# A change to a kernel

A Trainium2 kernel in Tile. Each change is traced through the code before it is run; then its result is given, and at the end why.

## The inputs

From the reference program:

~~~python
kernel_name = 'mk_conv_seq_d2_conv_nchw256_7e3a4a'
~~~

The reference program's inputs, by name, type and shape:

~~~text
x: float32 [2, 256, 64, 64]
L0_conv_mask: float32 [2, 1, 32, 32]
L0_conv_Wq: float32 [256, 256]
L0_conv_bq: float32 [256]
L0_conv_Wk: float32 [256, 256]
L0_conv_bk: float32 [256]
L0_conv_Wv: float32 [256, 256]
L0_conv_bv: float32 [256]
L0_conv_Wf: float32 [256, 512]
L0_conv_bf: float32 [256]
L1_conv_qkv_w: float32 [256, 768]
L1_conv_qkv_b: float32 [768]
L1_conv_out_w: float32 [256, 256]
L1_conv_out_b: float32 [256]
L1_conv_ca_w1: float32 [256, 64]
L1_conv_ca_b1: float32 [64]
L1_conv_ca_w2: float32 [64, 256]
L1_conv_ca_b2: float32 [256]
L1_conv_sa_w1: float32 [64, 4, 7, 7]
L1_conv_sa_b1: float32 [64]
L1_conv_bn1_g: float32 [64]
L1_conv_bn1_b: float32 [64]
L1_conv_bn1_m: float32 [64]
L1_conv_bn1_v: float32 [64]
L1_conv_sa_w2: float32 [256, 1, 7, 7]
L1_conv_sa_b2: float32 [256]
L1_conv_bn2_g: float32 [256]
L1_conv_bn2_b: float32 [256]
L1_conv_bn2_m: float32 [256]
L1_conv_bn2_v: float32 [256]
~~~

## The kernel

This version passes the check below.

~~~python
import math
from collections import deque
from contextlib import ExitStack
import concourse.bass as bass
import concourse.tile as tile
from concourse import mybir
from concourse.masks import make_identity
from concourse._compat import with_exitstack
F32 = mybir.dt.float32
I32 = mybir.dt.int32
AF = mybir.ActivationFunctionType
ALU = mybir.AluOpType
AX = mybir.AxisListType
PSUM = bass.MemoryType.PSUM
B, C, H, W = 2, 256, 64, 64
N = H * W
P = 128
KC = C // P
CH = 512
NCHUNK = N // CH
HEADS0, HD0 = 8, 32
NPAIR = HEADS0 // 2
HG = 4
NMB = N // P
PB = 4
NPIECE = NMB // PB
AHEAD = 2
HEADS1, HD1 = 4, 64
WS = 8
NW = W // WS
CR = 64
KS, PAD = 7, 3
WP = W + 2 * PAD
RB = 30
BLOCKS = ((0, 0, 24), (17, 24, 40), (34, 40, 64))
NG = C // 4
UG = 8
NU = NG // UG
UW = UG * KS
EPS = 1e-5
SCALE0 = 1.0 / math.sqrt(HD0)
SAFE = 60.0
@with_exitstack
def conv_seq_kernel(ctx: ExitStack, tc: tile.TileContext, a, out):
    nc = tc.nc
    const = ctx.enter_context(tc.tile_pool(name="const", bufs=1))
    dram = ctx.enter_context(tc.tile_pool(name="dram", bufs=1, space=bass.MemoryType.DRAM))
    ps = ctx.enter_context(tc.tile_pool(name="ps", bufs=3, space=PSUM))
    ps1 = ctx.enter_context(tc.tile_pool(name="ps1", bufs=2, space=PSUM))
    def psum2(name):
        return ps.tile([P, 2, CH], F32, tag="s", name=name)
    ident = const.tile([P, P], F32, name="ident")
    make_identity(nc, ident)
    ones = const.tile([P, P], F32, name="ones")
    nc.gpsimd.memset(ones, 1.0)
    headsum = const.tile([P, 32], F32, name="headsum")
    nc.gpsimd.memset(headsum, 0.0)
    for j in range(HG):
        nc.gpsimd.memset(headsum[32 * j : 32 * j + 32, j : j + 1], 1.0)
    def load(name, shape, src, eng, pool=const):
        t = pool.tile(shape, F32, name=name)
        eng.dma_start(t, src)
        return t
    xcs, ycs = [], []
    for u in range(2):
        t = const.tile([P, len(BLOCKS), UG, WP], F32, name=f"xc{u}")
        nc.gpsimd.memset(t, 0.0)
        nc.gpsimd.memset(t[0:1], 1.0)
        xcs.append(t)
        t = const.tile([P, 2, len(BLOCKS), WP], F32, name=f"yc{u}")
        nc.gpsimd.memset(t, 0.0)
        ycs.append(t)
    xo = const.tile([P, KC, WS, WP], F32, name="xo")
    nc.gpsimd.memset(xo, 0.0)
    pbd = []
    for u in range(2):
        t = const.tile([P, 8, P], F32, name=f"pbd{u}")
        nc.gpsimd.memset(t, 0.0)
        pbd.append(t)
    q_s = {
        (b, c): dram.tile([P, KC * CH], F32, name=f"qs_{b}_{c}")
        for b in range(B)
        for c in range(NCHUNK)
    }
    x_s = [dram.tile([H, C, WP], F32, name=f"xs_{b}") for b in range(B)]
    w1_s, w2_s = (dram.tile([NU, P, 32, UW], F32, name=f"w{i}s") for i in (1, 2))
    k_s, v_s = (
        {
            (b, g, p): dram.tile([P, PB * P], F32, name=f"{n}s_{b}_{g}_{p}")
            for b in range(B)
            for g in range(KC)
            for p in range(NPIECE)
        }
        for n in "kv"
    )
    nm = const.tile([P, B * NCHUNK], F32, name="nm")
    flag = const.tile([1, 1], I32, name="flag")
    with (
        tc.tile_pool(name="w0", bufs=1) as w0,
        tc.tile_pool(name="x0", bufs=3) as x0,
        tc.tile_pool(name="st0", bufs=2) as st0,
    ):
        def weight(n):
            return load(n, [P, KC, C], a[n].rearrange("(k p) o -> p k o", p=P), nc.scalar, w0)
        wq, wk, wv = weight("WqT"), weight("WkT"), weight("WvT")
        bias = {}
        for n in ("bq", "bk"):
            t = w0.tile([P, KC], F32, name=n)
            for g in range(KC):
                for j in range(HG):
                    h = HG * g + j
                    nc.scalar.dma_start(
                        t[32 * j : 32 * j + 32, g : g + 1], a[n][h % 2, :, h // 2 : h // 2 + 1]
                    )
            bias[n] = t
        for b in range(B):
            src = a["x"][b].rearrange("(k p) h w -> p k (h w)", p=P)
            for c in range(NCHUNK):
                x = x0.tile([P, KC, CH], F32, tag="x", name=f"x0_{b}_{c}")
                nc.sync.dma_start(x, src[:, :, c * CH : (c + 1) * CH])
                norms = ps1.tile([P, CH], F32, tag="av", name=f"nrm_{b}_{c}")
                for i, (n, w, eng) in enumerate((("q", wq, 0), ("k", wk, 1))):
                    s = psum2(f"{n}0_{b}_{c}")
                    for g in range(KC):
                        for kc in range(KC):
                            rhs = x[:, kc, :]
                            if n == "q":
                                rhs = rhs.rearrange("p (r w c) -> p w r c", r=WS, w=NW)
                            nc.tensor.matmul(
                                s[:, g, :],
                                w[:, kc, g * P : (g + 1) * P],
                                rhs,
                                start=(kc == 0),
                                stop=(kc == KC - 1),
                            )
                    t = st0.tile([P, KC, CH], F32, tag=n, name=f"{n}st_{b}_{c}")
                    sq = st0.tile([P, KC, CH], F32, tag="sq", name=f"{n}sq_{b}_{c}")
                    bt = bias["b" + n]
                    for g in range(KC):
                        nc.vector.tensor_scalar_add(t[:, g, :], s[:, g, :], bt[:, g : g + 1])
                        nc.scalar.activation(
                            sq[:, g, :], s[:, g, :], AF.Square, bias=bt[:, g : g + 1]
                        )
                    for g in range(KC):
                        r = 64 * i + 32 * g
                        nc.tensor.matmul(
                            norms[r : r + 32, :], headsum, sq[:, g, :], start=True, stop=True
                        )
                    if n == "q":
                        nc.sync.dma_start(q_s[b, c], t.rearrange("p g n -> p (g n)"))
                    else:
                        for g in range(KC):
                            nc.sync.dma_start(k_s[b, g, c], t[:, g, :])
                s = psum2(f"v0_{b}_{c}")
                sv = s.rearrange("p a (t o) -> p (a t) o", t=2)
                for m in range(4):
                    for kc in range(KC):
                        nc.tensor.matmul(
                            sv[:, m, :],
                            x[:, kc, m * P : (m + 1) * P],
                            wv[:, kc, :],
                            start=(kc == 0),
                            stop=(kc == KC - 1),
                        )
                v = st0.tile([P, KC, 4, P], F32, tag="v", name=f"vst_{b}_{c}")
                nc.scalar.copy(
                    v.rearrange("p g m d -> p m g d"),
                    sv.rearrange("p m (g d) -> p m g d", g=KC),
                )
                for g in range(KC):
                    nc.sync.dma_start(v_s[b, g, c], v[:, g].rearrange("p m d -> p (m d)"))
                i = b * NCHUNK + c
                nc.vector.tensor_reduce(nm[:, i : i + 1], norms, AX.X, ALU.max)
        top = w0.tile([P, 1], F32, name="top")
        nc.vector.tensor_reduce(top, nm, AX.X, ALU.max)
        row = psum2("toprow")
        nc.tensor.matmul(row[0:1, 0, 0:P], top, ident, start=True, stop=True)
        qk2 = w0.tile([1, 2], F32, name="qk2")
        nc.vector.tensor_reduce(
            qk2, row[0:1, 0, 0:P].rearrange("p (i r) -> p i r", i=2), AX.X, ALU.max
        )
        prod = w0.tile([1, 1], F32, name="prod")
        nc.vector.tensor_mul(prod, qk2[:, 0:1], qk2[:, 1:2])
        nc.vector.tensor_scalar(flag, prod, (SAFE / SCALE0) ** 2, None, ALU.is_le)
    wf = load("WfT", [P, 2 * KC, C], a["WfT"].rearrange("(k p) o -> p k o", p=P), nc.scalar)
    bv = load("bv", [P, KC], a["bv"], nc.scalar)
    bf = load("bf", [P, KC], a["bf"], nc.scalar)
    wqkv = load("qkv_w", [P, KC, 3 * C], a["qkv_w"].rearrange("(k p) o -> p k o", p=P), nc.scalar)
    bqkv = load("qkv_b", [P, 3 * KC], a["qkv_b"], nc.scalar)
    wo = load("out_w", [P, KC, C], a["out_w"].rearrange("(k p) o -> p k o", p=P), nc.scalar)
    bo = load("out_b", [P, KC], a["out_b"], nc.scalar)
    cw1 = load("ca_w1", [P, KC, CR], a["ca_w1"].rearrange("(k p) o -> p k o", p=P), nc.scalar)
    cb1 = load("ca_b1", [CR, 1], a["ca_b1"], nc.scalar)
    cw2 = load("ca_w2", [CR, C], a["ca_w2"], nc.scalar)
    cb2 = load("ca_b2", [P, KC], a["ca_b2"], nc.scalar)
    def batch_norm(name, t):
        g, beta, mean, var, cbias = (t[:, :, i] for i in range(5))
        sc, sh = (cwp.tile(list(g.shape), F32, name=name + i) for i in ("_sc", "_sh"))
        nc.vector.tensor_scalar_add(sc, var, EPS)
        nc.scalar.activation(sc, sc, AF.Sqrt)
        nc.vector.reciprocal(sc, sc)
        nc.vector.tensor_mul(sc, sc, g)
        nc.vector.tensor_sub(sh, cbias, mean)
        nc.vector.tensor_mul(sh, sh, sc)
        nc.vector.tensor_add(sh, sh, beta)
        return sc, sh
    cw = ExitStack()
    below = cw.enter_context(tc.tile_pool(name="below", bufs=1))
    below.tile([P, 25 * 1024], F32, name="room")
    cwp = cw.enter_context(tc.tile_pool(name="cw", bufs=1))
    rows = 32 + 4
    bn1 = cwp.tile([rows, NG, 5], F32, name="bn1")
    nc.gpsimd.dma_start(bn1, a["bn1"].rearrange("g s o -> (g s o)").partition_broadcast(rows))
    sc1, sh1 = batch_norm("bn1", bn1)
    raw1 = cwp.tile([rows, NG, KS], F32, name="raw1")
    m1 = cwp.tile([rows, NG, KS], F32, name="m1")
    nc.gpsimd.memset(m1, 0.0)
    src = a["sa_w1"].rearrange("(h g) k (y x) -> h k y g x", h=2, y=KS)
    for q in range(4):
        nc.gpsimd.dma_start(raw1[KS * q : KS * q + KS], src[q % 2, q // 2])
    nd = 4 * KS
    nc.vector.tensor_mul(
        m1[0:nd], raw1[0:nd], sc1[0:nd].unsqueeze(2).to_broadcast([nd, NG, KS])
    )
    nc.vector.tensor_copy(m1[32:33, :, PAD], sh1[32:33])
    hand = cwp.tile([1, NG, KS], F32, name="hand")
    nc.gpsimd.memset(hand, 0.0)
    nc.gpsimd.memset(hand[:, :, PAD : PAD + 1], 1.0)
    bn2 = cwp.tile([rows, 2, 16, 10], F32, name="bn2")
    nc.gpsimd.memset(bn2, 1.0)
    src = a["bn2"].rearrange("(h q j) s k -> h j q (s k)", h=2, j=4)
    for j in range(4):
        for h in range(2):
            nc.gpsimd.dma_start(
                bn2[KS * j : KS * j + KS, h], src[h, j].partition_broadcast(KS)
            )
            nc.gpsimd.dma_start(bn2[32 + j : 33 + j, h], src[h : h + 1, j])
    sc2, sh2 = batch_norm(
        "bn2", bn2.rearrange("p h q (s k) -> p (h q) s k", k=2)
    )
    raw2 = cwp.tile([rows, 16, 4, KS], F32, name="raw2")
    m2 = cwp.tile([rows, NU, 4, 2, KS], F32, name="m2")
    nc.gpsimd.memset(m2, 0.0)
    src = a["sa_w2"].rearrange("(h q j) k (y x) -> h k j y q x", h=2, j=4, y=KS)
    for i in range(4):
        for j in range(4):
            nc.gpsimd.dma_start(
                raw2[KS * j : KS * j + KS, :, i, :], src[i % 2, i // 2, j]
            )
    for i in range(4):
        h, k = i % 2, i // 2
        v = sc2.rearrange("p (h q) k -> p h q k", h=2)[:, h, :, k]
        nc.vector.tensor_mul(
            m2[0:nd, :, i],
            raw2[0:nd, :, i, :].rearrange("p (u q) x -> p u q x", q=2),
            v[0:nd].rearrange("p (u q) -> p u q", q=2).unsqueeze(3).to_broadcast(
                [nd, NU, 2, KS]
            ),
        )
        v = sh2.rearrange("p (h q) k -> p h q k", h=2)[:, h, :, k]
        nc.vector.tensor_copy(
            m2[32:36, :, i, :, PAD], v[32:36].rearrange("p (u q) -> p u q", q=2)
        )
    zero = cwp.tile([P, 32 * UW], F32, name="zero")
    nc.gpsimd.memset(zero, 0.0)
    for u in range(NU):
        for d in (w1_s, w2_s):
            nc.gpsimd.dma_start(d[u].rearrange("p m f -> p (m f)"), zero)
    r1_s = dram.tile([rows, NU, UW], F32, name="r1s")
    nc.gpsimd.dma_start(
        r1_s.rearrange("p u f -> p (u f)"), m1.rearrange("p g x -> p (g x)")
    )
    r2_s = dram.tile([rows, NU, UW], F32, name="r2s")
    nc.gpsimd.dma_start(
        r2_s.rearrange("p u f -> p (u f)"), m2.rearrange("p u i q x -> p (u i q x)")
    )
    h_s = dram.tile([1, NU, UW], F32, name="hs")
    nc.gpsimd.dma_start(
        h_s.rearrange("p u f -> p (u f)"), hand.rearrange("p g x -> p (g x)")
    )
    def spread(row, n):
        return row.rearrange("p u f -> u p f").to_broadcast([NU, n, UW])
    for d, m, sr, sq in ((w1_s, r1_s, 4, 1), (w2_s, r2_s, 1, 32)):
        band = d.rearrange("u p m f -> u (p m) f")
        for q in range(4):
            for dy in range(KS):
                r0, r1 = max(0, dy - PAD), min(RB, RB + dy - PAD)
                at0 = (sr * (1 + r0) + sq * q) * 32 + 1 + r0 - dy + PAD
                step = 32 * sr + 1
                nc.gpsimd.dma_start(
                    band[:, at0 : at0 + step * (r1 - r0 - 1) + 1 : step, :],
                    spread(m[KS * q + dy : KS * q + dy + 1], r1 - r0),
                )
            if d is w2_s or q == 0:
                at0 = 32 * sq * q
                nc.gpsimd.dma_start(
                    band[:, at0 + 1 : at0 + 1 + RB, :], spread(m[32 + q : 33 + q], RB)
                )
        if d is w1_s:
            nc.gpsimd.dma_start(band[:, 0:1, :], spread(h_s, 1))
    cw.close()
    nc.vector.tensor_scalar_mul(cb2, cb2, 0.5)
    s = psum2("bvf")
    for oc in range(KC):
        for kc in range(KC):
            nc.tensor.matmul(
                s[:, oc, 0:1],
                wf[:, KC + kc, oc * P : (oc + 1) * P],
                bv[:, kc : kc + 1],
                start=(kc == 0),
                stop=(kc == KC - 1),
            )
        nc.vector.tensor_add(bf[:, oc : oc + 1], s[:, oc, 0:1], bf[:, oc : oc + 1])
    for kc in range(KC):
        d = wf[:, kc, kc * P : (kc + 1) * P]
        nc.vector.tensor_sub(d, d, ident)
    def pipeline(arm, shifted, pools):
        kvp, qp, ep, fp, xpool, gp, wp, cp, wsp = pools
        slots = [
            (b, c, g, m)
            for b in range(B)
            for c in range(NCHUNK)
            for g in range(KC)
            for m in range(NMB)
        ]
        kts, vts, qts, xts, fts, mts = {}, {}, {}, {}, {}, {}
        es, acc, first = {}, {}, {}
        now = [0]
        later = deque()
        stages = deque()
        convs = deque()
        ahead = []
        def at(delay, action):
            later.append((now[0] + delay, action))
        def load_piece(n):
            if n * PB >= len(slots):
                return
            b, c, g, m = slots[n * PB]
            p = m // PB
            nm_ = f"{arm}_{b}_{c}_{g}_{p}"
            k = kvp.tile([P, PB * P], F32, tag="k", name=f"k{nm_}")
            nc.sync.dma_start(k, k_s[b, g, p])
            v = kvp.tile([P, PB, P], F32, tag="v", name=f"v{nm_}")
            nc.sync.dma_start(v, v_s[b, g, p].rearrange("p (m d) -> p m d", m=PB))
            kts[b, c, g, p], vts[b, c, g, p] = k, v
        def load_q(b, c):
            q = qp.tile([P, KC, CH], F32, tag="q", name=f"q{arm}_{b}_{c}")
            nc.sync.dma_start(q, q_s[b, c].rearrange("p (g n) -> p g n", g=KC))
            qts[b, c] = q
        def load_x(b, c):
            x = xpool.tile([P, KC, CH], F32, tag="x", name=f"x{arm}_{b}_{c}")
            src = a["x"][b].rearrange("(k p) h w -> p k (h w)", p=P)
            nc.sync.dma_start(x, src[:, :, c * CH : (c + 1) * CH])
            xts[b, c] = x
        def load_mask(b):
            h2 = H // 2
            mp = gp.tile([P, h2 + 2, h2 + 2], F32, tag="mp", name=f"mp{arm}_{b}")
            nc.sync.dma_start(mp[:, 1 : h2 + 1, 1 : h2 + 1], a["mask"][b].partition_broadcast(P))
            nc.gpsimd.tensor_copy(mp[:, 1 : h2 + 1, 0:1], mp[:, 1 : h2 + 1, 1:2])
            nc.gpsimd.tensor_copy(
                mp[:, 1 : h2 + 1, h2 + 1 : h2 + 2], mp[:, 1 : h2 + 1, h2 : h2 + 1]
            )
            nc.gpsimd.tensor_copy(mp[:, 0:1, :], mp[:, 1:2, :])
            nc.gpsimd.tensor_copy(mp[:, h2 + 1 : h2 + 2, :], mp[:, h2 : h2 + 1, :])
            mts[b] = mp
        def row_max(b, c, g):
            q = qts[b, c]
            mx = gp.tile([P, 4, HG, NCHUNK], F32, tag="mx", name=f"mx{arm}_{b}_{c}_{g}")
            for p in range(NPIECE):
                k = kvp.tile([P, PB * P], F32, tag="k", name=f"kx{arm}_{b}_{c}_{g}_{p}")
                nc.sync.dma_start(k, k_s[b, g, p])
                for nb in range(4):
                    for hh in range(2):
                        s = psum2(f"s1{arm}_{b}_{c}_{g}_{nb}_{p}_{hh}")
                        for h in range(2):
                            j = 2 * hh + h
                            r = slice(32 * j, 32 * j + 32)
                            nc.tensor.matmul(
                                s[:, h, :],
                                q[r, g, nb * P : (nb + 1) * P],
                                k[r, :],
                                start=True,
                                stop=True,
                            )
                        nc.vector.tensor_reduce(
                            mx[:, nb, 2 * hh : 2 * hh + 2, p], s, AX.X, ALU.max
                        )
            neg = gp.tile([P, 4, HG], F32, tag="neg", name=f"neg{arm}_{b}_{c}_{g}")
            nc.vector.tensor_reduce(neg, mx, AX.X, ALU.max, negate=True)
            rows = gp.tile([P, CH], F32, tag="rows", name=f"rows{arm}_{b}_{c}_{g}")
            for j in range(HG):
                s = psum2(f"sh{arm}_{b}_{c}_{g}_{j}")
                r = slice(32 * j, 32 * j + 1)
                for nb in range(4):
                    nc.tensor.matmul(
                        s[r, 0, nb * P : (nb + 1) * P],
                        neg[:, nb, j : j + 1],
                        ident,
                        start=True,
                        stop=True,
                    )
                nc.vector.tensor_copy(rows[r, :], s[r, 0, :])
            return rows
        shift = [None]
        def scores(i):
            b, c, g, m = slots[i]
            if shifted and m == 0:
                shift[0] = row_max(b, c, g)
            k, q = kts[b, c, g, m // PB], qts[b, c]
            cols = slice((m % PB) * P, (m % PB + 1) * P)
            tiles = [psum2(f"s{arm}_{i}_{hh}") for hh in range(2)]
            for j in range(HG):
                r = slice(32 * j, 32 * j + 32)
                o = tiles[j // 2][:, j % 2, :]
                nc.tensor.matmul(o, k[r, cols], q[r, g, :], start=True, stop=not shifted)
            if shifted:
                for j in range(HG):
                    r = slice(32 * j, 32 * j + 1)
                    o = tiles[j // 2][:, j % 2, :]
                    nc.tensor.matmul(o, ones[r, :], shift[0][r, :], start=False, stop=True)
            e = ep.tile([P, HG, CH], F32, tag="e", name=f"e{arm}_{i}")
            for hh in range(2):
                nc.scalar.activation(e[:, 2 * hh : 2 * hh + 2, :], tiles[hh], AF.Exp, scale=SCALE0)
            es[i] = e
        def products(i):
            b, c, g, m = slots[i]
            if m == 0:
                acc[0] = ps1.tile([P, CH], F32, tag="av", name=f"av{arm}_{i}")
                acc[1] = ep.tile([P, HG, CH], F32, tag="sum", name=f"sum{arm}_{i}", bufs=2)
            av, total = acc[0], acc[1]
            e, v = es[i], vts[b, c, g, m // PB]
            start, stop = m == 0, m == NMB - 1
            for j in range(HG):
                r = slice(32 * j, 32 * j + 32)
                nc.tensor.matmul(av[r, :], v[:, m % PB, r], e[:, j, :], start=start, stop=stop)
            if m > 0:
                nc.vector.tensor_add(total, first[0] if m == 1 else total, e)
            e = es.pop(i)
            if start:
                first[0] = e
            if stop:
                if g == 0:
                    fts[b, c] = fp.tile([P, KC, CH], F32, tag="f", name=f"f{arm}_{b}_{c}")
                f = fts[b, c]
                nc.scalar.copy(f[:, g, :], av)
                rd = fp.tile([P, CH], F32, tag="rd", name=f"rd{arm}_{i}")
                def denominators():
                    s = psum2(f"dn{arm}_{i}")
                    for j in range(HG):
                        r = slice(32 * j, 32 * j + 32)
                        nc.tensor.matmul(
                            s[r, 0, :], ones[:, 0:32], total[:, j, :], start=True, stop=True
                        )
                    nc.scalar.copy(rd, s[:, 0, :])
                def divide():
                    nc.vector.reciprocal(rd, rd)
                    nc.vector.tensor_mul(f[:, g, :], f[:, g, :], rd)
                at(2, denominators)
                at(3, divide)
        def mask(b, c):
            mp = mts[b]
            i0 = 4 * c + 1
            v = gp.tile([P, WS, H // 2 + 2], F32, tag="mv", name=f"mv{arm}_{b}_{c}")
            t = gp.tile([P, 2, WS, H // 2 + 2], F32, tag="mt", name=f"mt{arm}_{b}_{c}")
            t0 = t[:, 0, 0:4, :]
            nc.vector.tensor_scalar_mul(t0, mp[:, i0 : i0 + 4, :], 0.75)
            for o in range(2):
                nc.vector.scalar_tensor_tensor(
                    v[:, o : o + 7 : 2, :],
                    mp[:, i0 - 1 + 2 * o : i0 + 3 + 2 * o, :],
                    0.25,
                    t0,
                    ALU.mult,
                    ALU.add,
                )
            nc.vector.tensor_scalar_mul(t[:, 0], v, 0.75)
            nc.vector.tensor_scalar_mul(t[:, 1], v, 0.25)
            mc = gp.tile([P, CH], F32, tag="mc", name=f"mc{arm}_{b}_{c}")
            mw = mc.rearrange("p (w r c two) -> p two w r c", w=NW, r=WS, two=2)
            t4 = t.rearrange("p q r c -> p q c r")
            for o in range(2):
                for w in range(NW):
                    cc = slice(4 * w + 1, 4 * w + 5)
                    cn = slice(4 * w + 2 * o, 4 * w + 2 * o + 4)
                    nc.vector.tensor_add(
                        mw[:, o, w], t[:, 0, :, cc], t[:, 1, :, cn]
                    )
            return mc
        def stage(b, c):
            x, f = xts.pop((b, c)), fts.pop((b, c))
            if (b, c) == (B - 1, NCHUNK - 1):
                assert not convs
                ahead.append(convolve(b, conv_after[b, c]))
                next(ahead[0])
            tag = f"{arm}_{b}_{c}"
            mc = mask(b, c)
            yield
            s = psum2(f"hy{tag}")
            t = gp.tile([P, KC, CH], F32, tag="t", name=f"t{tag}")
            x1 = gp.tile([P, KC, CH], F32, tag="x1", name=f"x1{tag}")
            xw = [x[:, kc, :].rearrange("p (r w c) -> p w r c", r=WS, w=NW) for kc in range(KC)]
            for oc in range(KC):
                for kc in range(2 * KC):
                    nc.tensor.matmul(
                        s[:, oc, :],
                        wf[:, kc, oc * P : (oc + 1) * P],
                        xw[kc] if kc < KC else f[:, kc - KC, :],
                        start=(kc == 0),
                        stop=(kc == 2 * KC - 1),
                    )
            for oc in range(KC):
                nc.vector.scalar_tensor_tensor(
                    t[:, oc, :], s[:, oc, :], bf[:, oc : oc + 1], mc, ALU.add, ALU.mult
                )
                win = "p (w r c) -> p w r c"
                nc.vector.tensor_add(
                    x1[:, oc, :].rearrange(win, w=NW, r=WS),
                    t[:, oc, :].rearrange(win, w=NW, r=WS),
                    xw[oc],
                )
            nxt = (b, c + 1) if c + 1 < NCHUNK else (b + 1, 0)
            if nxt[0] < B:
                load_x(*nxt)
            yield
            s = psum2(f"ca1{tag}")
            for kc in range(KC):
                nc.tensor.matmul(
                    s[0:CR, 0, :], cw1[:, kc, :], x1[:, kc, :], start=(kc == 0), stop=(kc == KC - 1)
                )
            gt = gp.tile([CR, CH], F32, tag="g", name=f"g{tag}")
            nc.scalar.activation(gt, s[0:CR, 0, :], AF.Relu, bias=cb1)
            yield
            s = psum2(f"ca2{tag}")
            for oc in range(KC):
                nc.tensor.matmul(
                    s[:, oc, :], cw2[:, oc * P : (oc + 1) * P], gt, start=True, stop=True
                )
            t = gp.tile([P, KC, CH], F32, tag="t", name=f"sg{tag}")
            for oc in range(KC):
                nc.scalar.activation(
                    t[:, oc, :], s[:, oc, :], AF.Tanh, bias=cb2[:, oc : oc + 1], scale=0.5
                )
            nc.scalar.activation(t, t, AF.Copy, bias=0.5, scale=0.5)
            u = wp.tile([P, KC, CH], F32, tag="u", name=f"u{tag}")
            nc.vector.tensor_mul(u, x1, t)
            yield
            qk = wp.tile([P, 4, CH], F32, tag="qk", name=f"qk{tag}")
            for h in range(2):
                s = psum2(f"qk{tag}_{h}")
                for j in range(KC):
                    o = (2 * h + j) * P
                    for kc in range(KC):
                        nc.tensor.matmul(
                            s[:, j, :],
                            wqkv[:, kc, o : o + P],
                            u[:, kc, :],
                            start=(kc == 0),
                            stop=(kc == KC - 1),
                        )
                    n = 2 * h + j
                    nc.scalar.activation(
                        qk[:, n, :], s[:, j, :], AF.Identity, bias=bqkv[:, n : n + 1]
                    )
                yield
            v = wp.tile([P, 4, C], F32, tag="vw", name=f"vw{tag}")
            s = psum2(f"vw{tag}")
            sv = s.rearrange("p a (t o) -> p (a t) o", t=2)
            for t in range(4):
                for kc in range(KC):
                    nc.tensor.matmul(
                        sv[:, t, :],
                        u[:, kc, t * P : (t + 1) * P],
                        wqkv[:, kc, 2 * C : 3 * C],
                        start=(kc == 0),
                        stop=(kc == KC - 1),
                    )
            nc.scalar.copy(v, sv)
            yield
            s = psum2(f"sc{tag}")
            for hc in range(2):
                for t in range(4):
                    for w in range(2):
                        for h in range(2):
                            r = slice(64 * h, 64 * h + 64)
                            blk = 2 * t + hc
                            tok = slice(t * P + 64 * w, t * P + 64 * w + 64)
                            nc.tensor.matmul(
                                s[64 * w : 64 * w + 64, h, 64 * blk : 64 * blk + 64],
                                qk[r, hc, tok],
                                qk[r, 2 + hc, tok],
                                start=True,
                                stop=True,
                            )
            sb = s.rearrange("p u (n k) -> p (u n) k", k=64)
            mx = gp.tile([P, 16], F32, tag="mxw", name=f"mxw{tag}")
            nc.vector.tensor_reduce(mx, sb, AX.X, ALU.max)
            e = wp.tile([P, 16, 64], F32, tag="ew", name=f"ew{tag}")
            nc.vector.tensor_sub(e, sb, mx.unsqueeze(2).to_broadcast([P, 16, 64]))
            nc.scalar.activation(e, e, AF.Exp, scale=HD1**-0.5)
            yield
            rs = gp.tile([P, 16], F32, tag="rsw", name=f"rsw{tag}")
            nc.vector.tensor_reduce(rs, e, AX.X, ALU.add)
            nc.vector.reciprocal(rs, rs)
            for h in range(2):
                for w in range(2):
                    r = slice(64 * w, 64 * w + 64)
                    nc.vector.tensor_mul(
                        pbd[h][r, :, r],
                        e[r, 8 * h : 8 * h + 8, :],
                        rs[r, 8 * h : 8 * h + 8].unsqueeze(2).to_broadcast([64, 8, 64]),
                    )
            yield
            pt = wp.tile([P, 2, 8, P], F32, tag="qk", name=f"pt{tag}")
            for h in range(2):
                s = psum2(f"pt{tag}_{h}")
                st = s.rearrange("p a (n q) -> p (a n) q", q=P)
                for n in range(8):
                    nc.tensor.transpose(st[:, n, :], pbd[h][:, n, :], ident)
                nc.scalar.copy(pt[:, h], st)
                yield
            o = psum2(f"o{tag}")
            for hc in range(2):
                for t in range(4):
                    for h in range(2):
                        n = 2 * hc + h
                        nc.tensor.matmul(
                            o[64 * h : 64 * h + 64, hc, t * P : (t + 1) * P],
                            v[:, t, n * HD1 : (n + 1) * HD1],
                            pt[:, h, 2 * t + hc, :],
                            start=True,
                            stop=True,
                        )
            ot = wp.tile([P, KC, CH], F32, tag="ew", name=f"ot{tag}")
            for kc in range(KC):
                nc.scalar.activation(
                    ot[:, kc, :], o[:, kc, :], AF.Identity, bias=bqkv[:, 4 + kc : 5 + kc]
                )
            yield
            s = psum2(f"op{tag}")
            y = gp.tile([P, KC, CH], F32, tag="t", name=f"y{tag}")
            for oc in range(KC):
                for kc in range(KC):
                    nc.tensor.matmul(
                        s[:, oc, :],
                        wo[:, kc, oc * P : (oc + 1) * P],
                        ot[:, kc, :],
                        start=(kc == 0),
                        stop=(kc == KC - 1),
                    )
                nc.scalar.activation(y[:, oc, :], s[:, oc, :], AF.Identity, bias=bo[:, oc : oc + 1])
            yield
            for oc in range(KC):
                nc.vector.tensor_add(
                    xo[:, oc, :, PAD : PAD + W].rearrange("p r (w c) -> p w r c", c=WS),
                    y[:, oc, :].rearrange("p (w r c) -> p w r c", w=NW, r=WS),
                    u[:, oc, :].rearrange("p (w r c) -> p w r c", w=NW, r=WS),
                )
                nc.gpsimd.dma_start(
                    x_s[b][WS * c : WS * c + WS, oc * P : (oc + 1) * P, :].rearrange(
                        "r p w -> p r w"
                    ),
                    xo[:, oc],
                )
            if (b, c) in conv_after:
                convs.append(ahead.pop(0) if ahead else convolve(b, conv_after[b, c]))
        conv_after = {(b, NCHUNK - 1): (0, 1, 2) for b in range(B - 1)}
        conv_after[B - 1, 5] = (0, 1)
        conv_after[B - 1, NCHUNK - 1] = (2,)
        def convolve(b, blocks):
            nb = len(blocks)
            xs, w1s, w2s, ys = {}, {}, {}, {}
            dst = out[b].rearrange("(g i) r w -> i r g w", i=4)
            tag = f"{arm}_{b}_{blocks[0]}"
            def load_w(u):
                for ws, d, i in ((w1s, w1_s, 1), (w2s, w2_s, 2)):
                    t = wsp.tile([P, 32, UW], F32, tag="w", name=f"w{i}{tag}_{u}")
                    nc.sync.dma_start(t, d[u])
                    ws[u] = t
            def load_x(u):
                x = xs[u] = xcs[u % 2]
                for n, blk in enumerate(blocks):
                    r = BLOCKS[blk][0]
                    for q in range(4):
                        gs = slice(NG * q + UG * u, NG * q + UG * u + UG)
                        nc.sync.dma_start(x[4 + q : 4 + 4 * RB : 4, n], x_s[b][r : r + RB, gs, :])
            def conv1(u):
                if u >= NU:
                    return
                x, w = xs[u], w1s.pop(u).rearrange("p m (g d) -> p g d m", g=UG)
                s = psum2(f"c1{tag}_{u}")
                for q in range(2):
                    for d in range(KS):
                        for j in range(4):
                            nc.tensor.matmul(
                                s[32 * j : 32 * j + 32, q, 0 : nb * W],
                                w[:, 4 * q + j, d, :],
                                x[:, 0:nb, 4 * q + j, d : d + W],
                                start=(d == 0),
                                stop=(d == KS - 1),
                            )
                y = ys[u] = ycs[u % 2]
                nc.scalar.activation(
                    y[:, :, 0:nb, PAD : PAD + W],
                    s[:, :, 0 : nb * W].rearrange("p q (n x) -> p q n x", n=nb),
                    AF.Relu,
                )
            def conv2(u):
                y, w = ys.pop(u), w2s.pop(u).rearrange("p m (i q d) -> p q d (m i)", q=2, i=4)
                tiles = [psum2(f"c2{tag}_{u}_{hh}") for hh in range(2)]
                for q in range(2):
                    for d in range(KS):
                        for j in range(4):
                            r = slice(32 * j, 32 * j + 32)
                            nc.tensor.matmul(
                                tiles[j // 2][:, j % 2, q * nb * W : (q + 1) * nb * W],
                                w[r, q, d],
                                y[r, q, 0:nb, d : d + W],
                                start=(d == 0),
                                stop=(d == KS - 1),
                            )
                z = cp.tile([P, 2, 4, len(BLOCKS) * W], F32, tag="z", name=f"z{tag}_{u}")
                z = z[:, :, :, 0 : nb * W]
                for hh in range(2):
                    nc.scalar.activation(
                        z[:, :, 2 * hh : 2 * hh + 2, :],
                        tiles[hh][:, :, 0 : 2 * nb * W].rearrange("p j (q f) -> p q j f", q=2),
                        AF.Tanh,
                        scale=0.5,
                    )
                nc.scalar.activation(z, z, AF.Copy, bias=0.5, scale=0.5)
                return z
            def gate(u, z):
                x = xs.pop(u)
                z = z.rearrange("p q j (n x) -> p (q j) n x", n=nb)
                nc.vector.tensor_mul(
                    z, z, x[:, 0:nb, :, PAD : PAD + W].rearrange("p n g x -> p g n x")
                )
                for n, blk in enumerate(blocks):
                    x0, r0, r1 = BLOCKS[blk]
                    for i in range(4):
                        p0, p1 = (4 * (r + 1 - x0) + i for r in (r0, r1))
                        nc.gpsimd.dma_start(
                            dst[i, r0:r1, UG * u : UG * u + UG, :], z[p0 : p1 - 3 : 4, :, n, :]
                        )
            load_w(0)
            load_w(1)
            yield
            load_x(0)
            load_x(1)
            yield
            conv1(0)
            yield
            for u in range(NU):
                conv1(u + 1)
                yield
                z = conv2(u)
                yield
                gate(u, z)
                if u + 2 < NU:
                    load_w(u + 2)
                    load_x(u + 2)
                yield
        def run_convs():
            if convs and next(convs[0], convs) is convs:
                convs.popleft()
        def run_later():
            for _ in range(len(later)):
                due, action = later.popleft()
                if due <= now[0]:
                    action()
                else:
                    later.append((due, action))
        def run_stages():
            while stages:
                if next(stages[0], stages) is not stages:
                    return
                stages.popleft()
        load_q(0, 0)
        for n in range(AHEAD):
            load_piece(n)
        load_x(0, 0)
        load_mask(0)
        scores(0)
        for i, (b, c, g, m) in enumerate(slots):
            now[0] = i
            if m % PB == 0:
                load_piece(i // PB + AHEAD)
            if g == KC - 1 and m == 0:
                nxt = (b, c + 1) if c + 1 < NCHUNK else (b + 1, 0)
                if nxt[0] < B:
                    load_q(*nxt)
            if i + 1 < len(slots):
                scores(i + 1)
            products(i)
            if g == KC - 1 and m == NMB - 1:
                at(4, lambda b=b, c=c: stages.append(stage(b, c)))
                if c == NCHUNK - 1 and b + 1 < B:
                    at(32, lambda b=b: load_mask(b + 1))
            run_later()
            if i % 4 == 0:
                run_stages()
            if i % 4 == 2 or (i % 4 == 0 and (b, c) >= (B - 1, 6)):
                run_convs()
        while stages or convs or later:
            now[0] += 1
            run_later()
            run_stages()
            run_convs()
    def arm(name, shifted):
        with (
            tc.tile_pool(name=f"kv{name}", bufs=AHEAD + 1) as kvp,
            tc.tile_pool(name=f"q{name}", bufs=2) as qp,
            tc.tile_pool(name=f"e{name}", bufs=4) as ep,
            tc.tile_pool(name=f"f{name}", bufs=1) as fp,
            tc.tile_pool(name=f"x{name}", bufs=1) as xpool,
            tc.tile_pool(name=f"g{name}", bufs=1) as gp,
            tc.tile_pool(name=f"w{name}", bufs=1) as wp,
            tc.tile_pool(name=f"c{name}", bufs=2) as cp,
            tc.tile_pool(name=f"ws{name}", bufs=4) as wsp,
            tc.manual_schedule(),
        ):
            pipeline(name, shifted, (kvp, qp, ep, fp, xpool, gp, wp, cp, wsp))
    safe = nc.values_load(flag[0:1, 0:1], min_val=0, max_val=1)
    with tc.If(safe > 0) as cond:
        arm("a", False)
    with cond.Else():
        arm("b", True)
def _layout(inputs):
    import numpy as np
    t = {k: np.asarray(v) for k, v in inputs.items()}
    l0 = {k[len("L0_conv_") :]: v for k, v in t.items() if k.startswith("L0_conv_")}
    l1 = {k[len("L1_conv_") :]: v for k, v in t.items() if k.startswith("L1_conv_")}
    def cols(v):
        return v.reshape(-1, P).T
    def pairs(v):
        return v.reshape(NPAIR, 2, HD0).transpose(1, 2, 0)
    def shuffled(v):
        v = v.reshape((CR, 2, 2) + v.shape[1:])
        return np.moveaxis(v, (2, 0, 1), (0, 1, 2)).reshape((P, 2) + v.shape[3:])
    bn1 = np.stack([l1[n] for n in ("bn1_g", "bn1_b", "bn1_m", "bn1_v", "sa_b1")], 1)
    bn2 = np.stack([shuffled(l1[n]) for n in ("bn2_g", "bn2_b", "bn2_m", "bn2_v", "sa_b2")], 1)
    arrays = {
        "x": t["x"],
        "mask": l0["mask"][:, 0],
        "WqT": l0["Wq"].T,
        "WkT": l0["Wk"].T,
        "WvT": l0["Wv"].T,
        "WfT": l0["Wf"].T,
        "bq": pairs(l0["bq"]),
        "bk": pairs(l0["bk"]),
        "bv": cols(l0["bv"]),
        "bf": cols(l0["bf"]),
        "qkv_w": l1["qkv_w"],
        "qkv_b": cols(l1["qkv_b"]),
        "out_w": l1["out_w"],
        "out_b": cols(l1["out_b"]),
        "ca_w1": l1["ca_w1"],
        "ca_b1": l1["ca_b1"][:, None],
        "ca_w2": l1["ca_w2"],
        "ca_b2": cols(l1["ca_b2"]),
        "sa_w1": shuffled(l1["sa_w1"].reshape(C, KS * KS)),
        "sa_w2": shuffled(l1["sa_w2"].reshape(C, KS * KS)),
        "bn1": bn1[:, :, None],
        "bn2": bn2,
    }
    return {k: np.ascontiguousarray(v) for k, v in arrays.items()}
def kernel(**inputs):
    import concourse.bacc as bacc
    from concourse.bass_utils import run_bass_kernel_spmd
    arrays = _layout(inputs)
    nc = bacc.Bacc("TRN2", target_bir_lowering=False, num_devices=1)
    aps = {
        k: nc.dram_tensor(f"in_{k}_dram", v.shape, mybir.dt.from_np(v.dtype), kind="ExternalInput").ap()
        for k, v in arrays.items()
    }
    out = nc.dram_tensor("out_0_dram", (B, C, H, W), F32, kind="ExternalOutput").ap()
    with tile.TileContext(nc) as tc:
        conv_seq_kernel(tc, aps, out)
    r = run_bass_kernel_spmd(nc, [{f"in_{k}_dram": v for k, v in arrays.items()}], core_ids=[0])
    return r.results[0]["out_0_dram"]
~~~

## The check

Each version is built for the chip and then run in the instruction-level simulator with its race detector on. The run must end, and the outputs must be finite and agree with the reference within bounds. A version can fail by a data race, a semaphore race, a deadlock, NaN or inf, wrong values, a read of memory that it has not written, or a refusal by the build. The simulator fills memory that was never written with NaN and refuses most reads of bytes that still belong to an earlier tile. Tile gives a tile its slot at its first write; tiles of one tag take their slots in the order in which the code first writes them, while other ready work may be reordered; a deadlock over slots is found when the kernel is built. The race detector takes semaphore waits and drains, with what follows from them, as order. Queue order serves between TensorE's matmuls and transposes, except in the row-tile case below; on another engine it does not order a compute instruction's write after an earlier compute instruction's read, whatever the distance. It also counts as data races, when nothing orders them, two engines on one PSUM bank and 32-partition quadrant, reads included; two matmuls from different row tiles of one tiling mode into one bank and quadrant; and two Pool instructions in which different Q7 cores both read or both write the same 16 partitions, the cores being counted from each operand's start partition. A wait on an engine's compute instruction covers its earlier compute instructions. Most reads of SBUF or PSUM bytes last written under another tensor's name are refused, padding included.

## Change 1, to the kernel above

~~~diff
--- before.py
+++ after.py
@@ -118,8 +118,8 @@
             for c in range(NCHUNK):
                 x = x0.tile([P, KC, CH], F32, tag="x", name=f"x0_{b}_{c}")
                 nc.sync.dma_start(x, src[:, :, c * CH : (c + 1) * CH])
-                norms = ps1.tile([P, CH], F32, tag="av", name=f"nrm_{b}_{c}")
-                for i, (n, w, eng) in enumerate((("q", wq, 0), ("k", wk, 1))):
+                sqs = []
+                for n, w in (("q", wq), ("k", wk)):
                     s = psum2(f"{n}0_{b}_{c}")
                     for g in range(KC):
                         for kc in range(KC):
@@ -134,18 +134,14 @@
                                 stop=(kc == KC - 1),
                             )
                     t = st0.tile([P, KC, CH], F32, tag=n, name=f"{n}st_{b}_{c}")
-                    sq = st0.tile([P, KC, CH], F32, tag="sq", name=f"{n}sq_{b}_{c}")
+                    sq = st0.tile([P, KC, CH], F32, tag="sq", name=f"{n}sq_{b}_{c}", bufs=4)
                     bt = bias["b" + n]
                     for g in range(KC):
                         nc.vector.tensor_scalar_add(t[:, g, :], s[:, g, :], bt[:, g : g + 1])
                         nc.scalar.activation(
                             sq[:, g, :], s[:, g, :], AF.Square, bias=bt[:, g : g + 1]
                         )
-                    for g in range(KC):
-                        r = 64 * i + 32 * g
-                        nc.tensor.matmul(
-                            norms[r : r + 32, :], headsum, sq[:, g, :], start=True, stop=True
-                        )
+                    sqs += [sq[:, g, :] for g in range(KC)]
                     if n == "q":
                         nc.sync.dma_start(q_s[b, c], t.rearrange("p g n -> p (g n)"))
                     else:
@@ -162,6 +158,11 @@
                             start=(kc == 0),
                             stop=(kc == KC - 1),
                         )
+                norms = ps1.tile([P, CH], F32, tag="av", name=f"nrm_{b}_{c}")
+                for i, sq in enumerate(sqs):
+                    nc.tensor.matmul(
+                        norms[32 * i : 32 * i + 32, :], headsum, sq, start=True, stop=True
+                    )
                 v = st0.tile([P, KC, 4, P], F32, tag="v", name=f"vst_{b}_{c}")
                 nc.scalar.copy(
                     v.rearrange("p g m d -> p m g d"),
@@ -190,8 +191,11 @@
     wo = load("out_w", [P, KC, C], a["out_w"].rearrange("(k p) o -> p k o", p=P), nc.scalar)
     bo = load("out_b", [P, KC], a["out_b"], nc.scalar)
     cw1 = load("ca_w1", [P, KC, CR], a["ca_w1"].rearrange("(k p) o -> p k o", p=P), nc.scalar)
-    cb1 = load("ca_b1", [CR, 1], a["ca_b1"], nc.scalar)
-    cw2 = load("ca_w2", [CR, C], a["ca_w2"], nc.scalar)
+    cb1 = const.tile([P, 1], F32, name="ca_b1")
+    cw2 = const.tile([P, C], F32, name="ca_w2")
+    for h in range(2):
+        nc.scalar.dma_start(cb1[64 * h : 64 * h + 64], a["ca_b1"])
+        nc.scalar.dma_start(cw2[64 * h : 64 * h + 64], a["ca_w2"])
     cb2 = load("ca_b2", [P, KC], a["ca_b2"], nc.scalar)
     def batch_norm(name, t):
         g, beta, mean, var, cbias = (t[:, :, i] for i in range(5))
@@ -522,18 +526,30 @@
             if nxt[0] < B:
                 load_x(*nxt)
             yield
+            half = CH // 2
+            toks = [slice(half * h, half * h + half) for h in range(2)]
             s = psum2(f"ca1{tag}")
             for kc in range(KC):
+                for h in range(2):
+                    nc.tensor.matmul(
+                        s[64 * h : 64 * h + 64, 0, 0:half],
+                        cw1[:, kc, :],
+                        x1[:, kc, toks[h]],
+                        start=(kc == 0),
+                        stop=(kc == KC - 1),
+                    )
+            gt = gp.tile([P, half], F32, tag="g", name=f"g{tag}")
+            nc.scalar.activation(gt, s[:, 0, 0:half], AF.Relu, bias=cb1)
+            yield
+            s = psum2(f"ca2{tag}")
+            for oc, h in ((0, 0), (1, 1), (1, 0), (0, 1)):
+                r = slice(64 * h, 64 * h + 64)
                 nc.tensor.matmul(
-                    s[0:CR, 0, :], cw1[:, kc, :], x1[:, kc, :], start=(kc == 0), stop=(kc == KC - 1)
-                )
-            gt = gp.tile([CR, CH], F32, tag="g", name=f"g{tag}")
-            nc.scalar.activation(gt, s[0:CR, 0, :], AF.Relu, bias=cb1)
-            yield
-            s = psum2(f"ca2{tag}")
-            for oc in range(KC):
-                nc.tensor.matmul(
-                    s[:, oc, :], cw2[:, oc * P : (oc + 1) * P], gt, start=True, stop=True
+                    s[:, oc, toks[h]],
+                    cw2[r, oc * P : (oc + 1) * P],
+                    gt[r, :],
+                    start=True,
+                    stop=True,
                 )
             t = gp.tile([P, KC, CH], F32, tag="t", name=f"sg{tag}")
             for oc in range(KC):
~~~

### Trace

1. The diff, hunk by hunk.
- Hunk 1: the `norms` tile call leaves the top of the chunk loop; a Python list `sqs` is added; `i` and `eng` leave the q/k loop.
- Hunk 2: tag `sq` in `st0` gets `bufs=4`; the `headsum` matmuls are removed; the views `sq[:, g, :]` are collected.
- Hunk 3: `norms` (pool `ps1`, tag `av`) is allocated after the v matmuls; four matmuls write `norms[32*i : 32*i+32, :]`.
- Hunk 4: `cb1` becomes [128, 1] and `cw2` [128, 256], each filled by two DMAs at partitions 0 and 64.
- Hunk 5: ca1 writes `s[64h : 64h+64, 0, 0:256]`; `gt` (tag `g`) becomes [128, 256]; ca2 becomes four matmuls with K=64 into `s[:, oc, toks[h]]`.

2. Hunks 1 and 3, indices. Old row start `r = 64*i + 32*g`: q g0 at 0, q g1 at 32, k g0 at 64, k g1 at 96. `sqs` is ordered q g0, q g1, k g0, k g1, so `32*i` gives 0, 32, 64, 96. Identical. Does the reused name `i` corrupt the column of `nm`? `i = b * NCHUNK + c` is assigned after the new loop and before `tensor_reduce(nm[:, i : i + 1], norms, ...)`: 0 for (0,0), 8 for (1,0), 15 for (1,7). The column is right.

3. Hunk 3, PSUM. Each matmul has `headsum` [128, 32] stationary, so K=128, M=32, N=512: one bank, one quadrant each, `start=True, stop=True`. All four read from partition 0 over 128 rows, so they share one row tile and differ only in column tile; nothing accumulates. All 128 partitions and 512 columns are written before the reduce. Their TensorE neighbours are the v matmuls into the other tile `s`, also K=128. The removed matmuls carried the waits on the Square activations; the new ones read the same `sq` views and carry those waits again.

4. Hunk 2, slots. Can holding two `sq` tiles until after the v matmuls deadlock? Chunk 0 takes two of four slots, chunk 1 the other two, chunk 2 needs chunk 0's release, which follows chunk 0's `norms` matmuls. Those need an `av` slot (2 bufs), freed by the reduce of two chunks earlier, which depends on nothing later. The three `s` tiles per chunk (q, k, v; 3 bufs) are released by their own readers. No cycle forms. Space: `sq` grows from 2 × 4 KiB to 4 × 4 KiB per partition, in a phase whose scoped pools hold about 6 KiB (`w0`), 12 KiB (`x0`) and 40 KiB (`st0`), and which closes before the 100 KiB `room` tile.

5. Hunk 4. `a["ca_b1"]` is [64, 1] and `a["ca_w2"]` is [64, 256]; each destination slice spans 64 partitions with matching free size. Partitions 0..63 and 64..127 are disjoint and together cover both tiles under their own names before the first read. Bytes per partition stay 4 and 1024. `gt` shrinks from 2048 to 1024 bytes per partition.

6. Hunk 5, ca1. Order: (kc0,h0), (kc0,h1), (kc1,h0), (kc1,h1), all in bank 0 of `s`, columns 0:256. Does the second `start=True` wipe the first group's bits? The Trainium skill, PSUM — Partial Sum Buffer, states that a first matmul clears written-bits over the bank only on the quadrants it writes, and that groups in different quadrants are independent. h0 writes partitions 0..63 (quadrants 0, 1), h1 writes 64..127 (quadrants 2, 3). The kc=1 matmuls find their bits set and add. All four have K=128 from partition 0, so one row tile and queue order serves. The Relu reads `s[:, 0, 0:half]`, exactly the written region, with `cb1` on 128 partitions. So `gt[64h + r, t]` holds hidden channel r of token 256h + t.

7. Hunk 5, ca2 values. For (oc, h): `cw2[r, oc*128 : (oc+1)*128]` is [64, 128], `gt[r, :]` is [64, 256], both start at partition 64h; the output `s[:, oc, toks[h]]` is [128, 256]. The four pairs cover both banks and both halves. A later `start=True` in a bank clears bits, not data, and nothing accumulates. In program order the values equal the old ones.

8. Hunk 5, ca2 banks. The Trainium skill, TensorE: Matmul & The Clock Gate, states that the row tile position is where the operands start in SBUF, and that matmuls in distinct row groups run concurrently. `s` is [128, 2, 512] fp32, so `oc` is the 2 KiB bank.
- MM1 (0,0): row tile at 0, bank 0, columns 0:256, quadrants 0..3.
- MM2 (1,1): row tile at 64, bank 1, columns 256:512.
- MM3 (1,0): row tile at 0, bank 1, columns 0:256.
- MM4 (0,1): row tile at 64, bank 0, columns 256:512.
MM1 and MM2 are in different banks. MM2 and MM3 are adjacent on the queue, come from different row tiles of the same K=64, M=128 mode, and both write bank 1 on all four quadrants. MM1 and MM4 do the same on bank 0.

9. What orders MM2 before MM3? Tile gives these two TensorE instructions on one bank queue order only, and the check does not accept queue order across row tiles of one tiling mode in one bank and quadrant. Disjoint columns do not help: the Trainium skill, PSUM — Partial Sum Buffer, records a collision for TensorE writes from different row tiles of one tiling mode into one bank and quadrant, and guards by bank rather than address. Could a wait cover it? MM3 reads `gt` (from ScalarE's Relu) and `cw2` (from DMA); neither producer follows MM2. The slot release of `s` precedes all four. No `yield` lies inside the loop, and no instruction of another engine touches `s` until the Tanh. The pair is unordered.

10. Contrast with existing row-tiled code, to test the reading. The window scores use `r = slice(64*h, ...)` and write `s[..., h, ...]`, so the bank index equals the row tile. `scores` and `conv2` write `tiles[j // 2][:, j % 2, ...]`, one bank per row tile j. The new ca2 is the place where the bank follows `oc` while the row tile follows `h`, so each bank receives both row tiles.

11. The remainder. The Tanh reads `s[:, oc, :]`, fully written, and waits on the matmuls. `stage` is shared by both arms, so the fault is met whichever way `flag` goes. The operand start at partition 64 is a legal tile position, and each output lies within one bank.

12. Weighing. Steps 2 to 7 close: the preamble, the loads and ca1 are sound. The one fault is in ca2: (1,1) and (1,0) write bank 1 from row tiles 64 and 0 with nothing but queue order, and (0,0) with (0,1) repeats it on bank 0. It is present on every schedule and is first reached in `stage(0, 0)`. The forecast is a data race reported as a PSUM bank conflict between row tiles.

Verdict before the run: it fails with a data race (chance of passing: 7 in 100).

### Result

The version failed with a data race.

~~~text
PsumBankConflict: PSUM bank conflict (core 0): PE WRITE(ca2a_0_0_2531) and the earlier PE WRITE(ca2a_0_0_2531) both use PSUM bank 3, partitions 0-31, and nothing orders them: the earlier instruction is PE instruction #999 and engine PE is only synchronized with PE instructions through #985. PSUM collision: two Tensor Engine matmuls from different row tiles (stationary operands at SBUF partitions 64 and 0, tiling mode 64x128) write the same PSUM bank quadrant (partitions 0-127 and 0-127) without ordering. The PE array runs different row tiles of one tiling mode concurrently; on trn2 this is NRT error 1004 (PSUM_COLLISION) at 4 or more fp32 columns per matmul and silently wrong sums at 1-2 columns.
Prior Instruction I-2533 :  PE Matmult out=[dt.float32@ca2a_0_0_2531_set+768:[[1024, 128], [1, 256]]] in=[dt.float32@ga_0_0_2469_set+16384:[[256, 64], [1, 256]], dt.float32@ca_w2_979_set+16512:[[256, 64], [1, 128]]] start_tensor_calc=True stop_tensor_calc=True tile_size=(64, 128) tile_position=(64, 0)  update:S[PE_49]+=6
Current Instruction I-2534 :  PE Matmult out=[dt.float32@ca2a_0_0_2531_set+512:[[1024, 128], [1, 256]]] in=[dt.float32@ga_0_0_2469_set:[[256, 64], [1, 256]], dt.float32@ca_w2_979_set+128:[[256, 64], [1, 128]]] start_tensor_calc=True stop_tensor_calc=True tile_size=(64, 128) tile_position=(0, 0) 
~~~

## Trying a fix

Steps 8 and 9 found it. I-2533, offset 768, row tile 64, is MM2; I-2534, offset 512, row tile 0, is MM3. Both hit bank 3, and PE is synchronized only through #985. The bank must follow `h`, with the token halves rejoined at the Tanh.

~~~diff
--- before.py
+++ after.py
@@ -546,5 +546,5 @@
                 r = slice(64 * h, 64 * h + 64)
                 nc.tensor.matmul(
-                    s[:, oc, toks[h]],
+                    s[:, h, toks[oc]],
                     cw2[r, oc * P : (oc + 1) * P],
                     gt[r, :],
@@ -555,5 +555,9 @@
             for oc in range(KC):
                 nc.scalar.activation(
-                    t[:, oc, :], s[:, oc, :], AF.Tanh, bias=cb2[:, oc : oc + 1], scale=0.5
+                    t[:, oc, :].rearrange("p (h n) -> p h n", h=2),
+                    s[:, :, toks[oc]],
+                    AF.Tanh,
+                    bias=cb2[:, oc : oc + 1],
+                    scale=0.5,
                 )
             nc.scalar.activation(t, t, AF.Copy, bias=0.5, scale=0.5)
~~~

Each bank of the ca2 tile now takes only one row tile, so queue order suffices. The four outputs still cover 2 x 512 columns without overlap. Each Tanh reads 2 x 256 columns across both banks, in token order, after the matmuls. No tile or byte is added. What remains is a wrong view or a second fault later in the stage or the convolutions; neither shows in the code. Chance of passing: 93 in 100.

The patched version passed the check.

The run confirms that one row tile per bank cures the fault and that the regrouped Tanh gives right values; nothing was run on a chip. No order is added, and both row tiles may still overlap. No part of the change is given up. The unchanged hunks passed together, none tested alone. No other printed place needs mending.

## Why change 1 failed

The deciding rule is in the message: different row tiles of one tiling mode run concurrently and may not write one PSUM bank and quadrant unordered, even in disjoint columns. Before the change both ca2 matmuls read `cw2` and `gt` from partition 0, so there was one row tile and queue order served.

A chip would be harmed (not run): at 256 columns per matmul, the message's outcome for 4 or more fp32 columns is an error, when such writes overlap in time.

The trace in hindsight. Steps 8 and 9 decided it: they named the pair that the message prints, and the message settles step 9's question whether a wait covers it: none does. The second pair, (0,0) with (0,1) on the tile's bank 0, is not reported because the run stopped first (not run), and the patched version lacks it. Steps 2 to 6 are borne out in the simulator, as far as its one path goes, since the patched version keeps those lines. Step 7's output slices and step 11's Tanh input are replaced there, so no run shows the values of the old ones. The name `ca2a_0_0` confirms `stage(0, 0)` in arm a; step 11's claim for the other arm is not run.

To carry over. When a change splits a matmul's contraction operands over SBUF start partitions such as 0 and 64, list the row tile and the PSUM bank and quadrants of each matmul. Two row tiles of one tiling mode that write one bank and quadrant with nothing to order them can collide even in disjoint columns. Keep them off a shared bank and quadrant, most simply by letting the bank index follow the row tile, or put a wait between them.
